# Slot counts for long-lived per-batch tiles in a software-pipelined, hand-ordered two-layer GNN kernel

A Trainium2 kernel in Tile, reviewed for correctness before it was run.

## The reference

~~~python
import numpy as np
import jax
import jax.numpy as jnp
def _softmax(x, axis=-1):
    return jax.nn.softmax(x, axis=axis)
def _gelu(x):
    return jax.nn.gelu(x, approximate=True)
def _silu(x):
    return jax.nn.silu(x)
def _sigmoid(x):
    return jax.nn.sigmoid(x)
def _layernorm(x, axis=-1, eps=1e-5):
    m = jnp.mean(x, axis=axis, keepdims=True)
    v = jnp.var(x, axis=axis, keepdims=True)
    return (x - m) / jnp.sqrt(v + eps)
def _scatter_add(tgt, idx, src, axis=0):
    return tgt.at[idx].add(src)
def _segment_sum(src, seg, n):
    return jax.ops.segment_sum(src, seg, n)
kernel_name = 'mk_adj_preln_d2_adj_1024_4aee23'
def setup_inputs(seed: int = 0):
    np.random.seed(seed)
    _w = jnp.asarray
    def _rec_inputs():
        import jax
        import jax.numpy as jnp
        _gk = jax.random.key(seed)
        x = -0.0003929 + 0.9999 * jax.random.normal(jax.random.fold_in(_gk, 1), (32, 512, 1024), jnp.float32)
        _a = jax.random.bernoulli(jax.random.fold_in(_gk, 2), 0.015625, (512, 512))
        _a = jnp.logical_or(_a, jnp.swapaxes(_a, -1, -2))
        _a = jnp.logical_or(_a, jnp.eye(512, dtype=bool))
        _af = _a.astype(jnp.float32)
        _af = _af * jax.random.uniform(jax.random.fold_in(_gk, 3), (512, 512), jnp.float32, 0.05, 0.198159)
        adj = _af
        return x, adj
    x, adj = _rec_inputs()
    def _L0_gnn_setup():
        import jax, jax.numpy as jnp
        import numpy as np
        NEG_SLOPE = 0.01
        key = jax.random.key(seed)
        k1, k2, k3, k4, k5 = jax.random.split(key, 5)
        B, C, N, O = (32, 512, 1024, 512)
        x = jax.random.normal(k1, (B, C, N), dtype=jnp.float32)
        wq = jax.random.normal(k2, (C,), dtype=jnp.float32) * (1.0 / np.sqrt(C))
        wk = jax.random.normal(k3, (C,), dtype=jnp.float32) * (1.0 / np.sqrt(C))
        wm = jax.random.normal(k4, (O, C), dtype=jnp.float32) * (1.0 / np.sqrt(C))
        bm = jax.random.normal(k5, (O,), dtype=jnp.float32) * 0.01
        return {'x': x, 'wq': wq, 'wk': wk, 'wm': wm, 'bm': bm}
    _L0_gnn_all = _L0_gnn_setup()
    _L0_gnn_in = {k: v for k, v in _L0_gnn_all.items() if k in ('wq', 'wk', 'bm', )}
    del _L0_gnn_all
    def _L1_gnn_setup():
        import jax, jax.numpy as jnp
        import numpy as np
        DIM = 199
        K_HOP = 3
        def _khop_support(n, k):
            A = np.eye(n, dtype=np.float64)
            idx = np.arange(n)
            A[idx, (idx + 1) % n] = 1.0
            A[(idx + 1) % n, idx] = 1.0
            S = np.linalg.matrix_power(A, k)
            return (S > 0).astype(np.float32)
        key = jax.random.key(seed)
        kx, kk = jax.random.split(key)
        batch, n, f = (256, DIM, 1024)
        x = jax.random.normal(kx, (batch, n, f), dtype=jnp.float32)
        support = jnp.asarray(_khop_support(n, K_HOP))
        limit = float(np.sqrt(6.0 / (n + n)))
        kernel = jax.random.uniform(kk, (n, n), minval=-limit, maxval=limit, dtype=jnp.float32)
        bias = jnp.zeros((f,), dtype=jnp.float32)
        return {'x': x, 'support': support, 'kernel': kernel, 'bias': bias}
    _L1_gnn_all = _L1_gnn_setup()
    _L1_gnn_in = {k: v for k, v in _L1_gnn_all.items() if k in ('bias', )}
    del _L1_gnn_all
    return {
        "x": x,
        "adj": adj,
        "L0_gnn_wq": _L0_gnn_in["wq"],
        "L0_gnn_wk": _L0_gnn_in["wk"],
        "L0_gnn_bm": _L0_gnn_in["bm"],
        "L1_gnn_bias": _L1_gnn_in["bias"],
    }
def reference(x, adj, L0_gnn_wq, L0_gnn_wk, L0_gnn_bm, L1_gnn_bias):
    import jax
    import jax.numpy as jnp
    def _L0_gnn_ref(x, wq, wk, wm, bm):
        import jax, jax.numpy as jnp
        import numpy as np
        NEG_SLOPE = 0.01
        q = jnp.einsum('c,bcn->bn', wq, x)
        k = jnp.einsum('c,bcn->bn', wk, x)
        scores = q[:, None, :] + k[:, :, None]
        scores = jnp.where(scores > 0, scores, NEG_SLOPE * scores)
        att = jax.nn.softmax(scores, axis=-1)
        agg = jnp.einsum('bcn,bmn->bcm', x, att)
        out = jnp.einsum('oc,bcm->bom', wm, agg) + bm[None, :, None]
        return jax.nn.relu(out)
    def _L1_gnn_ref(x, support, kernel, bias):
        import jax, jax.numpy as jnp
        import numpy as np
        DIM = 199
        K_HOP = 3
        def _khop_support(n, k):
            A = np.eye(n, dtype=np.float64)
            idx = np.arange(n)
            A[idx, (idx + 1) % n] = 1.0
            A[(idx + 1) % n, idx] = 1.0
            S = np.linalg.matrix_power(A, k)
            return (S > 0).astype(np.float32)
        W = support * kernel
        out = jnp.einsum('bnf,nm->bmf', x, W)
        out = out + bias
        return out
    h = jnp.maximum(_layernorm(x, axis=-1), 0.0)
    x = x + _L0_gnn_ref(h, L0_gnn_wq, L0_gnn_wk, adj, L0_gnn_bm)
    h = jnp.maximum(_layernorm(x, axis=-1), 0.0)
    x = x + _L1_gnn_ref(h, adj, adj, L1_gnn_bias)
    return x
~~~

## The kernel before

This version deadlocked:

~~~text
DeadlockException: Deadlock detected!
Tile B_2_953 (needed by I-954, InstActivation from kernel.py::177) is waiting for a slot of tag 'B' of pool 'sp' (bufs=2); all of that tag's slots are held by B_0_265, B_1_513.
If the tiles on a line above must be live at the same time, raise bufs= for their tag or give some of them another tag.
  line 412, in kernel: with _tile.TileContext(nc) as tc:
~~~

~~~python
from contextlib import ExitStack
import concourse.bass as bass
import concourse.tile as tile
from concourse import mybir
from concourse.bass import ts
from concourse.masks import make_identity, make_lower_triangular, make_upper_triangular
from concourse._compat import with_exitstack
F32 = mybir.dt.float32
BF16 = mybir.dt.bfloat16
U32 = mybir.dt.uint32
AF = mybir.ActivationFunctionType
ALU = mybir.AluOpType
AX = mybir.AxisListType
P = 128
HALF = 512
SLOPE = 0.01
EPS = 1e-5
DATA = 126
SPLIT = 31
QUAD = 32
ROUND = 12582912.0
FAR = -1.0e30
ORDER = (4, 3, 5, 2, 6, 1, 7, 0, 8)
@with_exitstack
def kernel_body(
    ctx: ExitStack,
    tc: tile.TileContext,
    x: bass.AP,
    adj: bass.AP,
    wq: bass.AP,
    wk: bass.AP,
    bm: bass.AP,
    bias: bass.AP,
    out: bass.AP,
):
    nc = tc.nc
    B, C, N = x.shape
    NC = C // P
    NN = N // P
    NH = N // HALF
    NB = N // DATA + 1
    NQ = N * QUAD // P
    W = C + 1
    const = ctx.enter_context(tc.tile_pool(name="const", bufs=1))
    xp = ctx.enter_context(tc.tile_pool(name="xp", bufs=5))
    yp = ctx.enter_context(tc.tile_pool(name="yp", bufs=7))
    hp = ctx.enter_context(tc.tile_pool(name="hp", bufs=NC))
    vp = ctx.enter_context(tc.tile_pool(name="vp", bufs=5))
    vsp = ctx.enter_context(tc.tile_pool(name="vsp", bufs=5))
    tp = ctx.enter_context(tc.tile_pool(name="tp", bufs=4))
    gp = ctx.enter_context(tc.tile_pool(name="gp", bufs=2))
    wp = ctx.enter_context(tc.tile_pool(name="wp", bufs=1))
    sp = ctx.enter_context(tc.tile_pool(name="sp", bufs=2))
    dr = ctx.enter_context(tc.tile_pool(name="dr", bufs=1, space=bass.MemoryType.DRAM))
    ps = ctx.enter_context(tc.tile_pool(name="ps", bufs=2, space=bass.MemoryType.PSUM))
    ps_s = ctx.enter_context(tc.tile_pool(name="ps_s", bufs=1, space=bass.MemoryType.PSUM))
    adjn = gp.tile([P, NC, C], F32, tag="G", name="adjn")
    nc.sync.dma_start(adjn, adj.rearrange("(r p) c -> p r c", p=P))
    wqk = const.tile([P, NC, QUAD], F32, name="wqk")
    nc.vector.memset(wqk, 0.0)
    nc.scalar.dma_start(wqk[:, :, 0], wq.rearrange("(c p) -> p c", p=P))
    nc.scalar.dma_start(wqk[:, :, 1], wk.rearrange("(c p) -> p c", p=P))
    bm_sb = const.tile([P, NC], F32, name="bm_sb")
    nc.scalar.dma_start(bm_sb, bm.rearrange("(c p) -> p c", p=P))
    bias_sb = const.tile([P, N], F32, name="bias_sb")
    nc.scalar.dma_start(bias_sb, bias.partition_broadcast(P))
    ident = const.tile([P, P], F32, name="ident")
    make_identity(nc, ident)
    before = const.tile([P, P], F32, name="before")
    make_lower_triangular(nc, before, diag=False)
    mask_b = const.tile([P, P], F32, name="mask_b")
    make_upper_triangular(nc, mask_b, diag=False)
    nc.vector.memset(mask_b[:, 0:1], 1.0)
    mask_a = const.tile([P, P], F32, name="mask_a")
    make_lower_triangular(nc, mask_a, diag=True)
    nc.vector.memset(mask_a[:, 32:33], 1.0)
    ones = const.tile([P, P], F32, name="ones")
    nc.vector.memset(ones, 1.0)
    eps_sb = const.tile([P, 1], F32, name="eps_sb")
    nc.vector.memset(eps_sb, EPS)
    nbm = const.tile([P, NC], F32, name="nbm")
    nc.vector.tensor_scalar(nbm, bm_sb, -1.0, None, ALU.mult)
    vds = [dr.tile([NB * P, W], F32, name=f"vd_{i}") for i in range(2)]
    tds = [dr.tile([NB * P, 2 * W], F32, name=f"td_{i}") for i in range(2)]
    qds = [dr.tile([P // QUAD, NQ], F32, name=f"qd_{i}") for i in range(2)]
    pad = vp.tile([P, W], F32, tag="v", name="pad")
    nc.vector.memset(pad, 0.0)
    nc.vector.memset(pad[:, C : C + 1], FAR)
    for i in range(2):
        for h in range(NB):
            nc.sync.dma_start(vds[i][ts(h, P), :], pad)
    wmT = const.tile([P, NC, C], F32, name="wmT")
    for c in range(NC):
        pt = ps.tile([P, HALF], F32, tag="mm", name=f"pt_{c}")
        for o in range(NC):
            nc.tensor.transpose(pt[:, ts(o, P)], adjn[:, o, ts(c, P)], ident)
        nc.vector.tensor_copy(wmT[:, c, :], pt)
    wsq = const.tile([P, NC, C], F32, name="wsq")
    nc.gpsimd.tensor_tensor(wsq, adjn, adjn, ALU.mult)
    steps = []
    def at(t, f, *args):
        steps.append((t, len(steps), f, args))
    class Batch:
        pass
    def load(s):
        s.x = []
        for c in range(NC):
            t = xp.tile([P, N], F32, tag="x", name=f"x_{s.b}_{c}")
            nc.sync.dma_start(t, x[s.b, ts(c, P), :])
            s.x.append(t)
    def reload(s):
        s.x = []
        for c in range(NC):
            t = yp.tile([P, N], F32, tag="y", name=f"y_{s.b}_{c}")
            nc.sync.dma_start(t, x[s.b, ts(c, P), :])
            s.x.append(t)
    def shift(s, c):
        nc.gpsimd.tensor_scalar(s.x[c], s.x[c], bm_sb[:, c : c + 1], 1.0, ALU.add, ALU.mult)
    def stats(s, layer, c):
        if c == 0:
            s.mv = sp.tile([P, NC, 2], F32, tag=f"mv{layer}", name=f"mv{layer}_{s.b}")
        st = sp.tile([P, NH, 6], F32, tag=f"st{layer}", name=f"st{layer}_{s.b}_{c}")
        for i in range(NH):
            nc.vector.bn_stats(st[:, i, :], s.x[c][:, ts(i, HALF)])
        nc.vector.bn_aggr(s.mv[:, c, :], st.rearrange("p i s -> p (i s)"))
    def norm(s, layer):
        std = sp.tile([P, NC], F32, tag=f"std{layer}", name=f"std{layer}_{s.b}")
        nc.scalar.activation(std, s.mv[:, :, 1], AF.Sqrt, bias=eps_sb)
        s.rstd = sp.tile([P, NC], F32, tag=f"rstd{layer}", name=f"rstd{layer}_{s.b}")
        nc.vector.reciprocal(s.rstd, std)
        s.nmr = sp.tile([P, NC], F32, tag=f"nmr{layer}", name=f"nmr{layer}_{s.b}")
        nc.vector.scalar_tensor_tensor(s.nmr, s.mv[:, :, 0], -1.0, s.rstd, ALU.mult, ALU.mult)
        s.h = []
    def relu(s, layer, c):
        h = hp.tile(
            [P, N], F32, tag=f"h{layer}", name=f"h{layer}_{s.b}_{c}", bufs=NC + 1 - layer
        )
        nc.scalar.activation(
            h, s.x[c], AF.Relu, bias=s.nmr[:, c : c + 1], scale=s.rstd[:, c : c + 1]
        )
        s.h.append(h)
        if layer == 1:
            nc.gpsimd.tensor_tensor(s.x[c], s.x[c], bias_sb, ALU.add)
    def scores(s):
        pq = ps_s.tile([P, NQ], F32, tag="small", name=f"pq_{s.b}")
        for c in range(NC):
            for g in range(P // QUAD):
                nc.tensor.matmul(
                    pq[ts(g, QUAD), :], wqk[:, c, :], s.h[c][:, ts(g, NQ)],
                    start=(c == 0), stop=(c == NC - 1),
                )
        s.qr = sp.tile([P, NQ], F32, tag="qr", name=f"qr_{s.b}", bufs=1)
        nc.vector.tensor_copy(s.qr, pq)
        qd = qds[s.b % 2]
        nc.sync.dma_start(qd, s.qr[0:P:QUAD, :])
        s.qrow = wp.tile([P, N], F32, tag="qrow", name=f"qrow_{s.b}")
        nc.sync.dma_start(s.qrow, qd.rearrange("g n -> (g n)").partition_broadcast(P))
    def columns(s):
        pr = ps_s.tile([P, NQ // P, P], F32, tag="small", name=f"pr_{s.b}")
        for i in range(NQ // P):
            nc.tensor.transpose(pr[:, i, :], s.qr[:, ts(i, P)], ident)
        s.qk = sp.tile([P, 2, NN], F32, tag="qk", name=f"qk_{s.b}")
        for t in range(2):
            nc.vector.tensor_copy(
                s.qk[:, t, :].rearrange("p (g i) -> p g i", i=NQ // P),
                pr.rearrange("p i (g r) -> p g i r", r=QUAD)[:, :, :, t],
            )
    def factors(s):
        qmax = sp.tile([P, 1], F32, tag="qmax", name=f"qmax_{s.b}")
        nc.vector.tensor_reduce(qmax, s.qrow, AX.X, ALU.max)
        s.nq = sp.tile([P, 2], F32, tag="nq", name=f"nq_{s.b}")
        nc.vector.tensor_scalar(s.nq[:, 0:1], qmax, -1.0, None, ALU.mult)
        nc.vector.tensor_scalar(s.nq[:, 1:2], qmax, -SLOPE, None, ALU.mult)
        top = sp.tile([P, NN], F32, tag="top", name=f"top_{s.b}")
        nc.vector.tensor_scalar(top, s.qk[:, 1, :], qmax, 0.0, ALU.add, ALU.max)
        s.B = sp.tile([P, NN], F32, tag="B", name=f"B_{s.b}")
        nc.scalar.activation(s.B, top, AF.Exp, scale=SLOPE - 1.0)
        s.cnt = sp.tile([P, 3, NN], F32, tag="cnt", name=f"cnt_{s.b}")
        s.sgn = sp.tile([P, NN], F32, tag="sgn", name=f"sgn_{s.b}")
    def rank(s, j):
        qc = s.qk[:, 0, j : j + 1]
        junk = wp.tile([P, N], BF16, tag="junk", name=f"junk_{s.b}_{j}")
        first = 0.0
        if j:
            nc.vector.tensor_scalar(
                junk[:, 0 : j * P], s.qrow[:, 0 : j * P], qc, None, ALU.is_le, ALU.add,
                accum_out=s.cnt[:, 0, j : j + 1],
            )
            first = s.cnt[:, 0, j : j + 1]
        nc.vector.tensor_scalar(
            junk[:, j * P :], s.qrow[:, j * P :], qc, first, ALU.is_lt, ALU.add,
            accum_out=s.cnt[:, 1, j : j + 1],
        )
        nc.vector.scalar_tensor_tensor(
            junk[:, ts(j, P)], s.qrow[:, ts(j, P)], qc, before, ALU.is_equal, ALU.mult,
            accum_out=s.cnt[:, 2, j : j + 1],
        )
    def low(s, j):
        junk = wp.tile([P, N], BF16, tag="junk2", name=f"junk2_{s.b}_{j}")
        nc.scalar.activation(
            junk, s.qrow, AF.Sign, bias=s.qk[:, 1, j : j + 1], accum_out=s.sgn[:, j : j + 1]
        )
    def rows_of(rk, name, b):
        t = sp.tile([P, NN], F32, tag="it", name=f"it{name}_{b}")
        nc.vector.tensor_scalar(
            t, rk, 1.0 / DATA, 0.5 / DATA - 0.5, ALU.mult, ALU.add
        )
        nc.vector.tensor_scalar(t, t, ROUND, -ROUND, ALU.add, ALU.add)
        g = sp.tile([P, NN], F32, tag="ig", name=f"ig{name}_{b}")
        nc.vector.scalar_tensor_tensor(g, t, -float(DATA), rk, ALU.mult, ALU.add)
        nc.vector.tensor_scalar(g, g, SPLIT - 0.5, 1.0, ALU.is_gt, ALU.add)
        nc.vector.scalar_tensor_tensor(t, t, 2.0, rk, ALU.mult, ALU.add)
        idx = sp.tile([P, NN], U32, tag=f"idx{name}", name=f"idx{name}_{b}")
        nc.vector.tensor_tensor(idx, t, g, ALU.add)
        return idx
    def to_rows(s):
        rk = sp.tile([P, NN], F32, tag="rk", name=f"rk_{s.b}")
        nc.vector.tensor_tensor(rk, s.cnt[:, 1, :], s.cnt[:, 2, :], ALU.add)
        s.idx = rows_of(rk, "q", s.b)
    def from_rows(s):
        rk = sp.tile([P, NN], F32, tag="rk2", name=f"rk2_{s.b}")
        nc.vector.tensor_scalar(rk, s.sgn, -0.5, N / 2.0, ALU.mult, ALU.add)
        nc.vector.tensor_scalar(rk, rk, ROUND, -ROUND, ALU.add, ALU.add)
        s.idg = rows_of(rk, "r", s.b)
    def value(s, j):
        pv = ps.tile([P, HALF], F32, tag="mm", name=f"pv_{s.b}_{j}")
        for c in range(NC):
            nc.tensor.matmul(
                pv, s.h[c][:, ts(j, P)], wmT[:, c, :], start=(c == 0), stop=(c == NC - 1)
            )
        s.pv[j] = pv
    def spread(s, j):
        v = vp.tile([P, W], F32, tag="v", name=f"v_{s.b}_{j}")
        nc.gpsimd.tensor_copy(v[:, C:W], s.qk[:, 0, j : j + 1])
        nc.scalar.copy(v[:, 0:C], s.pv.pop(j))
        s.v[j] = v
    def scatter(s, j):
        nc.gpsimd.indirect_dma_start(
            vds[s.b % 2][:, :], bass.IndirectOffsetOnAxis(ap=s.idx[:, j : j + 1], axis=0),
            s.v.pop(j)[:, :], None,
        )
    def fetch(s):
        for i in range(0, NB, 3):
            t = vsp.tile([P, 3, W], F32, tag="vs", name=f"vs_{s.b}_{i}")
            for n in range(3):
                h = ORDER[i + n]
                s.vs[h] = t[:, n, :]
                nc.sync.dma_start(t[:, n, :], vds[s.b % 2][ts(h, P), :])
            s.vq.append(t[:, :, C])
    def weights(s):
        s.w = sp.tile([P, 2, NB], F32, tag="w", name=f"w_{s.b}")
        q = sp.tile([P, NB], F32, tag="q", name=f"q_{s.b}")
        for i, t in enumerate(s.vq):
            for n in range(3):
                h = ORDER[3 * i + n]
                nc.vector.tensor_copy(q[:, h : h + 1], t[:, n : n + 1])
        nc.scalar.activation(s.w[:, 0, :], q, AF.Exp, bias=s.nq[:, 0:1])
        nc.scalar.activation(s.w[:, 1, :], q, AF.Exp, bias=s.nq[:, 1:2], scale=SLOPE)
        e = sp.tile([P, 2, NB], F32, tag="e", name=f"e_{s.b}")
        nc.vector.memset(e, 0.0)
        for h in range(NB - 2, -1, -1):
            nc.vector.tensor_tensor(
                e[:, 0, h : h + 1], e[:, 0, h + 1 : h + 2], s.w[:, 0, h + 1 : h + 2], ALU.add
            )
        for h in range(1, NB):
            nc.vector.tensor_tensor(
                e[:, 1, h : h + 1], e[:, 1, h - 1 : h], s.w[:, 1, h - 1 : h], ALU.add
            )
        pd = ps_s.tile([P, 2, NB], F32, tag="small", name=f"pd_{s.b}")
        for k, mask in enumerate((mask_a, mask_b)):
            nc.tensor.matmul(pd[:, k, :], mask, s.w[:, k, :], start=True, stop=False)
            nc.tensor.matmul(pd[:, k, :], ones, e[:, k, :], start=False, stop=True)
        s.den = sp.tile([P, 2, NB], F32, tag="den", name=f"den_{s.b}")
        nc.vector.tensor_copy(s.den, pd)
        nc.gpsimd.memset(s.vs[NB - 1][32:33, 0:C], 0.0)
        nc.gpsimd.memset(s.vs[0][0:1, 0:C], 0.0)
    def stationary(s, i):
        s.sm[i] = []
        for k, (mask, h, row) in enumerate(((mask_a, NB - 1 - i, 32), (mask_b, i, 0))):
            m = sp.tile([P, P], F32, tag="sm", name=f"sm_{s.b}_{i}_{k}", bufs=6)
            nc.vector.tensor_scalar(
                m, mask, s.w[:, k, h : h + 1], ident[:, row : row + 1], ALU.mult, ALU.add
            )
            s.sm[i].append(m)
    def scan(s, i):
        s.pt[i] = []
        for k, h in enumerate((NB - 1 - i, i)):
            p = ps.tile([P, C], F32, tag="sc", name=f"sc_{s.b}_{i}_{k}", bufs=3)
            nc.tensor.matmul(p, s.sm[i][k], s.vs[h][:, 0:C], start=True, stop=True)
            s.pt[i].append(p)
        s.sm.pop(i)
    def sums(s, i):
        for k, h in enumerate((NB - 1 - i, i)):
            t = tp.tile([P, W], F32, tag="t", name=f"t_{s.b}_{i}_{k}")
            nc.scalar.copy(t[:, 0:C], s.pt[i][k])
            if i < NB - 1:
                row, to = (32, h - 1) if k == 0 else (0, h + 1)
                nc.gpsimd.tensor_copy(s.vs[to][row : row + 1, 0:C], t[row : row + 1, 0:C])
            nc.gpsimd.tensor_copy(t[:, C:W], s.den[:, k, h : h + 1])
            nc.sync.dma_start(tds[s.b % 2][ts(h, P), k * W : (k + 1) * W], t)
        s.pt.pop(i)
    def gather(s, j):
        if j % 4 == 0:
            s.g[j // 4] = gp.tile([P, 4, 2 * W], F32, tag="G", name=f"g_{s.b}_{j // 4}")
        nc.gpsimd.indirect_dma_start(
            s.g[j // 4][:, j % 4, :], None,
            tds[s.b % 2][:, :], bass.IndirectOffsetOnAxis(ap=s.idg[:, j : j + 1], axis=0),
        )
    def share(s, i):
        g = s.g[i]
        bb = s.B[:, 4 * i : 4 * i + 4]
        den = sp.tile([P, 4], F32, tag="dn", name=f"dn_{s.b}_{i}")
        nc.vector.tensor_tensor(den, g[:, :, 2 * W - 1], bb, ALU.mult)
        nc.vector.tensor_tensor(den, den, g[:, :, W - 1], ALU.add)
        rd = sp.tile([P, 2, 4], F32, tag="rd", name=f"rd_{s.b}_{i}")
        nc.vector.reciprocal(rd[:, 0, :], den)
        nc.vector.tensor_tensor(rd[:, 1, :], rd[:, 0, :], bb, ALU.mult)
        s.r[i] = []
        for j in range(4):
            r = g[:, j, 0:C]
            nc.scalar.mul(r, g[:, j, 0:C], rd[:, 0, j : j + 1])
            nc.vector.scalar_tensor_tensor(
                r, g[:, j, W : W + C], rd[:, 1, j : j + 1], r, ALU.mult, ALU.add
            )
            s.r[i].append(r)
    def turn(s, i, o):
        pt = ps.tile([P, HALF], F32, tag="tr", name=f"tr_{s.b}_{i}_{o}")
        for j in range(4):
            nc.tensor.transpose(pt[:, ts(j, P)], s.r[i][j][:, ts(o, P)], ident)
        xh = s.x[o][:, ts(i, HALF)]
        nc.vector.scalar_tensor_tensor(xh, pt, nbm[:, o : o + 1], xh, ALU.max, ALU.add)
    def propagate(s, c, i):
        pg = ps.tile([P, HALF], F32, tag="mm", name=f"pg_{s.b}_{c}_{i}")
        for r in range(NC):
            nc.tensor.matmul(
                pg, wsq[:, r, ts(c, P)], s.h[r][:, ts(i, HALF)],
                start=(r == 0), stop=(r == NC - 1),
            )
        s.pg[c, i] = pg
    def finish(s, c, i):
        xh = s.x[c][:, ts(i, HALF)]
        nc.vector.tensor_tensor(xh, xh, s.pg.pop((c, i)), ALU.add)
        if i == NH - 1:
            nc.sync.dma_start(out[s.b, ts(c, P), :], s.x[c])
    T = 80.0
    for b in range(B):
        s = Batch()
        s.b, s.pv, s.v, s.sm, s.pt, s.g, s.r, s.pg = b, {}, {}, {}, {}, {}, {}, {}
        s.vs, s.vq = {}, []
        t0 = b * T
        at(t0 - 18, load, s)
        for c in range(NC):
            at(t0 + 0 + 3 * c, stats, s, 0, c)
            at(t0 + 32 + 2.6 * c, relu, s, 0, c)
        at(t0 + 16, norm, s, 0)
        at(t0 + 45, scores, s)
        at(t0 + 48, columns, s)
        at(t0 + 66, factors, s)
        for j in range(NN):
            at(t0 + 67 + 3.2 * j, rank, s, j)
            at(t0 + 67 + 3.2 * j, low, s, j)
            at(t0 + 80 + 4.4 * j, value, s, j)
            at(t0 + 84.5 + 4.4 * j, spread, s, j)
            at(t0 + 96 + max(1.5 * j, 4.4 * j - 9), scatter, s, j)
        at(t0 + 93, to_rows, s)
        at(t0 + 95, from_rows, s)
        at(t0 + 125, fetch, s)
        at(t0 + 150, weights, s)
        for i in range(NB):
            at(t0 + 153 + 8.2 * i, stationary, s, i)
            at(t0 + 160 + 8.2 * i, scan, s, i)
            at(t0 + 162 + 8.2 * i, sums, s, i)
        at(t0 + 230, reload, s)
        for j in range(NN):
            at(t0 + 240 + 1.5 * j, gather, s, j)
        for c in range(NC):
            at(t0 + 246 + 2 * c, shift, s, c)
        for i in range(2):
            at(t0 + 260 + 9 * i, share, s, i)
            for o in range(NC):
                at(t0 + 265 + 9 * i + 1.5 * o, turn, s, i, o)
        for c in range(NC):
            at(t0 + 276 + 3 * c, stats, s, 1, c)
            at(t0 + 290 + 2.6 * c, relu, s, 1, c)
        at(t0 + 288, norm, s, 1)
        for c in range(NC):
            for i in range(NH):
                u = 2 * c + i
                at(t0 + 302 + 4.4 * u, propagate, s, c, i)
                at(t0 + 306 + 4.4 * u, finish, s, c, i)
    steps.sort(key=lambda e: e[:2])
    with tc.manual_schedule():
        for _, _, f, args in steps:
            f(*args)
_INS = ["x", "adj", "L0_gnn_wq", "L0_gnn_wk", "L0_gnn_bm", "L1_gnn_bias"]
def kernel(**inputs):
    import numpy as _np
    import concourse.bacc as _bacc
    import concourse.tile as _tile
    from concourse import mybir as _mybir
    from concourse.bass_utils import run_bass_kernel_spmd as _run
    nc = _bacc.Bacc("TRN2", target_bir_lowering=False, num_devices=1)
    arrays, args = {}, []
    for name in _INS:
        a = _np.ascontiguousarray(inputs[name])
        arrays[f"in_{name}_dram"] = a
        args.append(
            nc.dram_tensor(f"in_{name}_dram", a.shape, _mybir.dt.from_np(a.dtype), kind="ExternalInput").ap()
        )
    shape = inputs["x"].shape
    args.append(nc.dram_tensor("out_0_dram", shape, _mybir.dt.float32, kind="ExternalOutput").ap())
    with _tile.TileContext(nc) as tc:
        kernel_body(tc, *args)
    r = _run(nc, [arrays], core_ids=[0])
    return r.results[0]["out_0_dram"]
~~~

## The change

The kernel runs 32 batches through a sorted, prefix-sum form of the LeakyReLU attention layer and then the graph-propagation layer. Batches start 80 schedule units apart, and the steps are emitted in a hand-written time order under `tc.manual_schedule()`. The exponential factor `B` is made early in a batch and consumed only at `share`, while two younger batches are already under way, so its two slots were too few. The change gives `B` four slots and the row-index tiles three, so that each survives until its last reader.

~~~diff
--- before.py
+++ after.py
@@ -172,9 +172,9 @@
         nc.vector.tensor_scalar(s.nq[:, 0:1], qmax, -1.0, None, ALU.mult)
         nc.vector.tensor_scalar(s.nq[:, 1:2], qmax, -SLOPE, None, ALU.mult)
         top = sp.tile([P, NN], F32, tag="top", name=f"top_{s.b}")
         nc.vector.tensor_scalar(top, s.qk[:, 1, :], qmax, 0.0, ALU.add, ALU.max)
-        s.B = sp.tile([P, NN], F32, tag="B", name=f"B_{s.b}")
+        s.B = sp.tile([P, NN], F32, tag="B", name=f"B_{s.b}", bufs=4)
         nc.scalar.activation(s.B, top, AF.Exp, scale=SLOPE - 1.0)
         s.cnt = sp.tile([P, 3, NN], F32, tag="cnt", name=f"cnt_{s.b}")
         s.sgn = sp.tile([P, NN], F32, tag="sgn", name=f"sgn_{s.b}")
     def rank(s, j):
@@ -209,9 +209,9 @@
         g = sp.tile([P, NN], F32, tag="ig", name=f"ig{name}_{b}")
         nc.vector.scalar_tensor_tensor(g, t, -float(DATA), rk, ALU.mult, ALU.add)
         nc.vector.tensor_scalar(g, g, SPLIT - 0.5, 1.0, ALU.is_gt, ALU.add)
         nc.vector.scalar_tensor_tensor(t, t, 2.0, rk, ALU.mult, ALU.add)
-        idx = sp.tile([P, NN], U32, tag=f"idx{name}", name=f"idx{name}_{b}")
+        idx = sp.tile([P, NN], U32, tag=f"idx{name}", name=f"idx{name}_{b}", bufs=3)
         nc.vector.tensor_tensor(idx, t, g, ALU.add)
         return idx
     def to_rows(s):
         rk = sp.tile([P, NN], F32, tag="rk", name=f"rk_{s.b}")
~~~

## The check

The check is the build for the chip, then a run in the instruction-level simulator with its race detector on. The run must end, and the outputs must be finite and agree with the reference within bounds. The ways it can end:

A. it passes
B. a data race: two accesses to the same memory (SBUF, PSUM or DRAM) that nothing orders, a PSUM bank conflict among them
C. a semaphore race: a wait that different increments can meet, or an increment or clear that is not ordered with a wait and can change what the wait sees
D. deadlock or hang: instructions wait on each other for ever, whether the build finds the cycle, the simulator stops, or the run times out
E. NaN or inf turns up in an output or on the way
F. wrong values: finite, but they differ from the reference by more than the check allows
G. a read of memory that was never written or still holds another tile's data, or an access out of bounds
H. the build refuses the kernel: no space, an operand or instruction that the hardware rules do not allow, or a check of the builder such as low-precision accumulation
I. the chip stops the program with an error

## The review, before the run

**What the earlier message says about order.** `B_2` is first written at 160+66 = 226. `B_0` is last read by `share(0,1)` at 269. No data dependence runs from `B_2` to that `share`, so the deadlock was possible only because `manual_schedule` keeps emitted order, at least within each engine. Every tag must therefore have its old tile's last access emitted before the new tile takes a slot, at least where both sit on one engine's queue.

**The changed tags.**
- `B` lives from t0+66 to t0+269, which is 203 units, so three tiles overlap. Four slots are enough.
- `idxr` lives from t0+95 to t0+250.5. The third tile arrives at t0+255, so even two slots held, and three are safe.
- `idxq` lives from 93 to 117.8, which is safe.

**Other tags, in step order.**
- `x`: loaded at t0-18, last read by `relu` at 39.8; the next load is at 62. Safe.
- `h0`: last `value` at 110.8, next `relu` at 112. Safe.
- `h1`: last `propagate` at 332.8, next at 370. Safe.
- `vs`, 5 slots: the (4,3,5) tile is last used by scan 5 at 201. The next fetch, at 205, needs 2+3 = 5. Exactly enough.
- `v`: at most four live. `t`, `tr` and `small` are released inside the step that fills them. `sc` and `sm` are safe.
- `w` ends at 218.6 and `den` at 227.6; the next `weights` is at 230. `nq`, `qk`, `cnt`, `sgn` and `qrow` are safe. `G` ends at 278.5, next at 320.

**Tag `y`, seven slots.** `reload` writes four tiles at t0+230, so batch 1 reloads at 80+230 = 310. `y_0_0` is last accessed by `finish(0, c=0, i=1)`, scheduled at 306 + 4.4·1 = 310.4. That step issues `nc.sync.dma_start(out[s.b, ts(c, P), :], s.x[c])`. The other three batch-0 tiles finish at 319.2, 328 and 336.8.

At 310 all four batch-0 tiles are still held. `y_1_0` to `y_1_2` take the three free slots, and `y_1_3` would be an eighth live tile. Its load, `nc.sync.dma_start(t, x[s.b, ts(c, P), :])`, waits for `y_0_0`. The store that releases `y_0_0` is emitted 0.4 later on the same sync queue, behind the waiting load. Neither can go first. Strict total order and per-engine order both give this cycle. The diff does not touch `yp`.

**Tag `mm`, two slots.** `propagate` of batch b-3 interleaves with `value` of batch b. Relative to b, pg5 is live from 84.0 to 88.0, pv0 from 80 to 84.5, and pv1 wants a slot at 84.4. That is three live tiles under strict total order, reached at 324.4. Under per-engine order ScalarE's `spread` frees pv0, so this place is doubtful, but it comes after 310.

**Space.** SBUF comes to about 207,000 bytes per partition, against the about 208 KiB that the SBUF page of the Trainium skill gives as usable. The change adds about 128 bytes. PSUM uses 2+3+2+1 = 8 banks. An eighth `y` buffer of 4,096 bytes would also fit.

**Data and numerics.**
- Pad rows carry `FAR`, so their weights become 0. Rows 0 and 32 are skipped by the index arithmetic: remainders 0–30 map to rows 1–31, and 31–125 to rows 33–127.
- `sums` writes both halves of every `tds` block before `gather`. Each `vds`/`tds` buffer is reused two batches later, after its readers.
- `turn` computes max(z, -bm) + x + bm, which equals x + relu(z + bm).
- No value fault was found, but the build does not get that far.

**Least trust:** `yp` with `bufs=7` against `at(t0 + 230, reload, s)`.

A 3%, B 1%, C 0.5%, D 92%, E 0.5%, F 1.5%, G 0.5%, H 0.5%, I 0.5%.

Forecast: D.

## The result

The version deadlocked.

~~~text
DeadlockException: Deadlock detected!
Tile y_1_3_1584 (needed by I-1585, InstDMACopy from kernel.py::115) is waiting for a slot of tag 'y' of pool 'yp' (bufs=7); all of that tag's slots are held by y_0_0_970, y_0_1_972, y_0_2_974, y_0_3_976, y_1_0_1578, y_1_1_1580, y_1_2_1582.
Tile pv_3_5_1906 (needed by I-1907, InstMatmult from kernel.py::228) is waiting for a slot of tag 'mm' of pool 'ps' (bufs=2); all of that tag's slots are held by pv_3_3_1826, pv_3_4_1868.
If the tiles on a line above must be live at the same time, raise bufs= for their tag or give some of them another tag.
  line 412, in kernel: with _tile.TileContext(nc) as tc:
~~~

## The repair

A later version passed the same check. Against the failing version:

~~~diff
--- before.py
+++ after.py
@@ -108,12 +108,10 @@
             t = xp.tile([P, N], F32, tag="x", name=f"x_{s.b}_{c}")
             nc.sync.dma_start(t, x[s.b, ts(c, P), :])
             s.x.append(t)
-    def reload(s):
-        s.x = []
-        for c in range(NC):
-            t = yp.tile([P, N], F32, tag="y", name=f"y_{s.b}_{c}")
-            nc.sync.dma_start(t, x[s.b, ts(c, P), :])
-            s.x.append(t)
+    def reload(s, c):
+        t = yp.tile([P, N], F32, tag="y", name=f"y_{s.b}_{c}")
+        nc.sync.dma_start(t, x[s.b, ts(c, P), :])
+        s.x[c] = t
     def shift(s, c):
         nc.gpsimd.tensor_scalar(s.x[c], s.x[c], bm_sb[:, c : c + 1], 1.0, ALU.add, ALU.mult)
     def stats(s, layer, c):
@@ -370,11 +368,11 @@
             at(t0 + 153 + 8.2 * i, stationary, s, i)
             at(t0 + 160 + 8.2 * i, scan, s, i)
             at(t0 + 162 + 8.2 * i, sums, s, i)
-        at(t0 + 230, reload, s)
         for j in range(NN):
             at(t0 + 240 + 1.5 * j, gather, s, j)
         for c in range(NC):
-            at(t0 + 246 + 2 * c, shift, s, c)
+            at(t0 + 232 + 4 * c, reload, s, c)
+            at(t0 + 250 + 3 * c, shift, s, c)
         for i in range(2):
             at(t0 + 260 + 9 * i, share, s, i)
             for o in range(NC):
~~~

## Which parts matter

Each of these was run through the same check:

- only the part of the repair at lines 373 to 373 (from `at(t0 + 230, reload, s)`) of the failing version: deadlocked ("DeadlockException: Deadlock detected! / Tile x_1_1_252 (needed by I-253, InstDMACopy from kernel.py::109) is waiting for a slot of tag 'x' of pool 'xp' (bufs=5); all of that tag's slots are held by x_0_0_183, x_0_1_185, x_0_2_187, x_0_3_189, x_1_0_250. / Tile pv_0_5_411 (needed by I-412, InstMatmult from kernel.py::228) is waiting for a slot of tag 'mm' of pool 'ps' (bufs=2); all of that tag's slots are held by pv_0_3_365, pv_0_4_397.")
- the repair without its part at lines 377 to 377 (from `at(t0 + 246 + 2 * c, shift, s, c)`) of the failing version: deadlocked ("DeadlockException: Deadlock detected! / Tile x_1_1_252 (needed by I-253, InstDMACopy from kernel.py::109) is waiting for a slot of tag 'x' of pool 'xp' (bufs=5); all of that tag's slots are held by x_0_0_183, x_0_1_185, x_0_2_187, x_0_3_189, x_1_0_250. / Tile pv_0_5_411 (needed by I-412, InstMatmult from kernel.py::226) is waiting for a slot of tag 'mm' of pool 'ps' (bufs=2); all of that tag's slots are held by pv_0_3_365, pv_0_4_397.")

## Why

**The fault.** Two lines disagree about time, and `yp` has seven slots:

- `at(t0 + 230, reload, s)` loads all four `y` tiles of a batch in one step.
- `at(t0 + 306 + 4.4 * u, finish, s, c, i)` ends each `y` tile with `nc.sync.dma_start(out[s.b, ts(c, P), :], s.x[c])`, at the odd values of `u`.

Batch 1 (t0 = 80) reloads at 310. Batch 0's four stores fall at 310.4, 319.2, 328 and 336.8.

**Code order.** The holders `y_0_0` to `y_0_3` are written first, at 230. The waiter `y_1_3` comes at 310, after `y_1_0` to `y_1_2` have taken the last three slots. The first instruction that could free a slot, the store of `y_0_0`, comes 0.4 later.

The load and the store are both on `nc.sync`, and `tc.manual_schedule()` keeps that queue in emitted order. So the load of `y_1_3` waits for `y_0_0` to be released, and the store that releases it stands behind the load. The message's first tile line lists exactly these seven holders.

**The second line.** `pv_3_5` is emitted at 240 + 80 + 22 = 342, after the sync queue has stopped. Its slot must come from `spread(3, 3)` at 337.7 or `spread(3, 4)` at 342.1. `shift(1, 3)` at 332 needs `y_1_3` and stops GpSimd, which also makes the first write of each `v` tile. That is a plausible link. However, `spread(3, 2)` at 333.3 also follows that shift, and `pv_3_2` is not among the holders, so the exact link is not settled. The passing version leaves tag `mm` and all its times alone, so this line is a consequence and not a second shortage.

**Why it appears now.** `B_2` was first written at 226, before 310, so the earlier deadlock came first. The new message no longer names `B`. No run shows that the `idx` tiles needed their third slot.

**The repair.** `reload(s, c)` now loads one tile, at t0 + 232 + 4c. For batch 1 that is 312, 316, 320 and 324. The store of `y_0_0` (310.4) now precedes every one of these loads, and that of `y_0_1` (319.2) precedes the last two. At 324 the live tiles are `y_0_2`, `y_0_3` and four of batch 1, six of seven. This removes the cycle itself. The assignment `s.x[c] = t` goes with the per-tile form.

**The part runs.** Both leave `reload` unscheduled. The first only deletes the old call. The second drops the hunk that holds the new reload call together with the new shift time. Layer 1 then keeps using `x_0_0` to `x_0_3` from `xp`, so batch 1's `load` at 62 finds one free slot and `x_1_1` waits.

Their `pv` line can be traced. `stats(1, 0, 1)` at 83 stops VectorE, `norm` of batch 1 at 96 stops ScalarE, and `spread(0, 3)` at 97.7 stands behind it. These runs show that the deletion without the new call deadlocks. They say nothing about moving `shift` to `t0 + 250 + 3 * c`. The old shift times (246 to 252) already follow the new reloads (232 to 244), so that move seems unnecessary to the deadlock (not run).

Moving the whole `reload` past t0 + 230.4 but still before the first `shift`, or setting `bufs=8` on `yp`, should also break the cycle (neither run).

## On a chip

The build stops, so nothing reaches the chip from this version. If the same order were issued there, it would hang too: the Trainium skill's page "DMA: Bandwidth & Descriptors" says a DMA's semaphore wait happens on the issuing sequencer before dispatch, so the waiting load would hold the store behind it on the sync queue. No run shows this.

## The review in hindsight

The forecast was right, and the message's first tile line matches the review's tile and holders; the message names no queue, but its line 115 is the `nc.sync` load in `reload`. The deciding step was to compare two emission times across batches instead of counting average lifetimes: "The store that releases `y_0_0` is emitted 0.4 later on the same sync queue, behind the waiting load." It also checked tags the diff did not touch, where the fault lay.

On tag `mm` the review left open whether order is total or per engine, and wrote "three live tiles under strict total order". The repair settles this. The times of `propagate` and `value` are unchanged and that version passes, so a strict total order cannot be what the builder enforces. The earlier `B` deadlock did not separate the two readings, and the review was right to call the place doubtful.

The remark that an eighth `y` buffer would fit was an estimate and has not been run.

## What to carry to other kernels

When a slot count is raised to clear one deadlock in a hand-ordered pipeline, list every tag again: a deadlock emitted later can hide behind the first. For each tag, compare the emission time of the new tile's first write with that of the old tile's last access in the overlapping batch. If every slot is held and the last access of each holder stands behind the new tile's first write on the same queue, even a gap of 0.4 units closes a cycle. Of several waiting tiles in a deadlock message, trace the one emitted earliest first, since the others may only be its consequences.
